# Selective state-space scan block followed by a top-2 mixture of experts

A Trainium2 kernel in raw Bass, and a series of changes to it. Each change is traced through the code, then its result is given.

Each engine runs its own program, and counted semaphores order them; several start above zero so that the first trips pass. The scan takes 32 steps, 16 states for each of two token halves. The tensor engine broadcasts B and C rows into pairs of PSUM banks, the scalar engine copies B into `bsb` and forms decays in `da`, GpSimd multiplies into `dbu`, and the vector engine scans, multiplies by C and leaves products that the tensor engine sums into `y`; `bsb`, `da`, `dbu` and `h` are rings of four slots. The gated, normalised rows are then scattered to expert slots in DRAM. Eight experts run in turn with operands split into high and low parts, three matmuls per product, and the results are gathered from and scattered to `out`.

## The inputs

The reference program's inputs, by name, type and shape:

~~~text
x: float32 [4, 256, 256]
ctx_1024: float32 [4, 256, 128]
L0_xattn_in_proj_w: float32 [256, 128]
L0_xattn_conv_w: float32 [256, 4]
L0_xattn_conv_b: float32 [256]
L0_xattn_x_proj_w: float32 [40, 256]
L0_xattn_dt_proj_w: float32 [256, 8]
L0_xattn_dt_proj_b: float32 [256]
L0_xattn_A_log: float32 [256, 16]
L0_xattn_D: float32 [256]
L0_ffn_Wg: float32 [256, 8]
L0_ffn_w1: float32 [8, 256, 1024]
L0_ffn_w2: float32 [8, 1024, 256]
~~~

## The kernel

This version passes the check below. Parts that the changes do not touch are left out, as marked.

~~~python
from contextlib import ExitStack
import numpy as np
import concourse.bass as bass
from concourse import mybir
F32 = mybir.dt.float32
F32R = mybir.dt.float32r
BF16 = mybir.dt.bfloat16
U32 = mybir.dt.uint32
ALU = mybir.AluOpType
ACT = mybir.ActivationFunctionType
AX = mybir.AxisListType
P = 128
B, L, DM = 4, 256, 256
DC = 128
DI, DS, TAPS, DR = 256, 16, 4, 8
EC = DI // P
T = B * L
TILES = T // P
HALVES = 2
HT = T // HALVES
HTILES = HT // P
HB = B // HALVES
NE, TOPK, DFF = 8, 2, 1024
CAP = (5 * T * TOPK // NE + 3) // 4
SLOTS = NE * CAP
ET = (CAP + P - 1) // P
EROWS = [min(P, CAP - t * P) for t in range(ET)]
FC = DFF // P
KC = DM // P
ROW = DM + 2
DROPPED = 8192.0
EPS = 1e-5
CB, DTB, DSK, ALOG, NCH = 0, 1, 2, 3, 3 + DS
CID, CTRI, CDST = 0, P, 2 * P
CIOTA = CDST + TILES
NCONST = CIOTA + NE
BC = 2 * DS
XPC = 3 * BC + DR
WP = 4
FP = FC // WP
RING = 4
SUMS = 2
AHEAD = RING + 1
PROJ, DELTA, ZTURN, TURN, LOGIT, COUNT = 4, 6, 9, 2, 4, 9
W1_LATER = 4
SILU = RING + 1
def halves(hb):
    return slice(hb * HT, (hb + 1) * HT)
def build(nc, x, ctx_t, inproj_t, xproj_t, dtproj_t, conv_w, chan, wg, w1, w2, consts, slot_numbers, sel,
          out):
    xe_dram = nc.dram_tensor("expert_rows", [SLOTS, ROW], F32, kind="Internal").ap()
    with ExitStack() as ctx:
        def alloc(stack, name, shape, dt=F32):
            return stack.enter_context(nc.sbuf_tensor(name, shape, dt))
        def sb(name, shape, dt=F32):
            return alloc(ctx, name, shape, dt)
# ... lines 57 to 102 left out
        def sm(name, shape, dt=F32):
            return alloc(scan_mem, name, shape, dt)
# ... lines 105 to 140 left out
        ps = ctx.enter_context(nc.psum_tensor("ps", [P, 8, HT], F32))
        y = ps[:, 0:2, :].rearrange("p b (t e) -> p (b t) e", e=DI)
        WORK, CBANK, BBANK = 2, 4, 6
        PBANK, DBANK = [BBANK, WORK], [WORK, WORK + 1, WORK + 1, WORK]
        s = {n: ctx.enter_context(nc.semaphore(n)) for n in (
            "ctx_in0 ctx_in1 inp_in x_in small_in sel_in w1_in w2_in xe_in fill_made xe_filled "
            "z_stats z_rstd z_scale zs_done zt_psum zt_done wg_psum wg_done "
            "cw_in ch_in cw_done conv_psum u_done xp_psum dtlo_done hi_done stack_done "
            "dt_psum sp_abs sp_exp sp_relu sp_sum sp_ln delta_done du_done a_exp a_done "
            "b_psum first_dbu b_done c_psum da_done scan_done dbu_done mult_done ysum_done "
            "y_half y_used x1_done ln_var ln_rstd ln_scale xn_done xt_psum xt_done lg_psum lg_done top_sub top_exp "
            "multi_done pos_psum pos_done gates_done slots_done scattered0 scattered1 takes_done numbers_in meta_in "
            "w1hi_done w1lo_done w2hi_done w2lo_done xet_psum xthi_done xtlo_done meta_done "
            "h_psum hthi_done htlo_done o_psum o_done r_psum so_far_set so_far_in r_done res_out x1_out dve_step").split()}
        block = ctx.enter_context(nc.Block())
        @block.sync
        def _(sp):
            sp.dma_start(inps, inproj_t).then_inc(s["inp_in"], 16)
            for hb in range(HALVES):
                sp.dma_start(ctxs[:, halves(hb)], ctx_t[:, halves(hb)]).then_inc(s[f"ctx_in{hb}"], 16)
            sp.dma_start(xnat[:], x).then_inc(s["x_in"], 16)
            sp.dma_start(cst[:], consts).then_inc(s["small_in"], 16)
            sp.dma_start(dtps[3 * BC:3 * BC + DR, :], dtproj_t).then_inc(s["small_in"], 16)
            sp.dma_start(wgs[:], wg).then_inc(s["small_in"], 16)
            sp.dma_start(sels[:], sel).then_inc(s["sel_in"], 16)
            sp.wait_ge(s["fill_made"], 1)
            sp.dma_start(xe_dram.rearrange("(t p) r -> p t r", p=P),
                         fill[:, None, :].to_broadcast([P, SLOTS // P, ROW])).then_inc(s["xe_filled"], 16)
            sp.wait_ge(s["delta_done"], EC * HALVES)
            sp.dma_start(w1raw[:], w1[0]).then_inc(s["w1_in"], 16)
            sp.wait_ge(s["zt_psum"], TILES // 2)
            sp.dma_start(w2raw[:], w2[0]).then_inc(s["w2_in"], 16)
            def rows_in(e):
                sp.dma_start(xe[:, 0:2, :], xe_dram[e * CAP:e * CAP + 2 * P].rearrange("(t p) r -> p t r", p=P)).then_inc(s["xe_in"], 16)
                sp.dma_start(xe[0:EROWS[2], 2, :], xe_dram[e * CAP + 2 * P:(e + 1) * CAP]).then_inc(s["xe_in"], 16)
            sp.dma_start(numbers[:], slot_numbers).then_inc(s["numbers_in"], 16)
            sp.wait_ge(s["scattered0"], 16 * HTILES * TOPK)
            rows_in(0)
            for hb in range(HALVES):
                sp.wait_ge(s["x1_done"], 2 * hb + 2)
                sp.dma_start(out[halves(hb)].rearrange("(t p) d -> p t d", p=P),
                             x1[:, hb * HTILES:(hb + 1) * HTILES, :]).then_inc(s["x1_out"], 16)
            for e in range(1, NE):
                if e == 1:
                    sp.wait_ge(s["scattered1"], 16 * HTILES * TOPK)
                    sp.dma_start(meta0[:, 0:2, :], xe_dram[0:2 * P, DM:ROW].rearrange("(t p) r -> p t r", p=P)
                                 ).then_inc(s["meta_in"], 16)
                    sp.dma_start(meta0[0:EROWS[2], 2, :], xe_dram[2 * P:CAP, DM:ROW]
                                 ).then_inc(s["meta_in"], 16)
                sp.wait_ge(s["xet_psum"], e - 1 + KC)
                if e > 1:
                    sp.wait_ge(s["meta_done"], 2 * e)
                rows_in(e)
                sp.wait_ge(s["w1hi_done"], WP * e)
                sp.wait_ge(s["w1lo_done"], WP * e)
                sp.wait_ge(s["h_psum"], FC * (e - 1) + W1_LATER)
                sp.dma_start(w1raw[:], w1[e]).then_inc(s["w1_in"], 16)
                sp.wait_ge(s["w2hi_done"], WP * e)
                sp.wait_ge(s["w2lo_done"], WP * e)
                sp.dma_start(w2raw[:], w2[e]).then_inc(s["w2_in"], 16)
            sp.wait_ge(s["x1_out"], 16 * HALVES)
            sp.wait_ge(s["res_out"], 16 * NE * ET)
        @block.gpsimd
        def _(pool):
            nc.gpsimd.memset(onesf[:], 1.0)
            nc.gpsimd.memset(ones[:], 1.0)
            nc.gpsimd.memset(nhalf[:], -0.5)
            nc.gpsimd.memset(fill[:, 0:DM + 1], 0.0)
            nc.gpsimd.memset(fill[:, DM + 1:ROW], DROPPED).then_inc(s["fill_made"], 1)
            pool.sem_inc(s["dbu_done"], RING + 1)
            pool.wait_ge(s["z_stats"], 1)
            pool.wait_ge(s["fill_made"], 1)
            nc.gpsimd.tensor_tensor(rz[:], vz[:], nhalf[:], ALU.pow).then_inc(s["z_rstd"], 1)
            def max_plus_exp(hb):
                for c in range(EC):
                    pool.wait_ge(s["sp_relu"], hb * EC + c + 1)
                    pool.wait_ge(s["sp_exp"], hb * EC + c + 1)
                    nc.gpsimd.tensor_tensor(spr[hb][:, c, :], spr[hb][:, c, :], spe[hb][:, c, :], ALU.add
                                            ).then_inc(s["sp_sum"], 1)
            def delta_u(hb, chunks):
                for c in chunks:
                    pool.wait_ge(s["delta_done"], EC * hb + c + 1)
                    nc.gpsimd.tensor_tensor(du[:, c, halves(hb)], delta[:, c, halves(hb)],
                                            u[:, c, halves(hb)], ALU.mult).then_inc(s["du_done"], 1)
            def step(hb, g, r):
                pool.wait_ge(s["b_done"], g + 1)
                pool.wait_ge(s["scan_done"], g + 1)
                nc.gpsimd.tensor_tensor(dbu[r][:], du[:, :, halves(hb)],
                                        bsb[r][:, None, :].to_broadcast([P, EC, HT]), ALU.mult
                                        ).then_inc(s["dbu_done"], 1)
            def steps(hb, lo, hi):
                with pool.Fori(lo, hi) as i:
                    for r in range(RING):
                        step(hb, RING * i + r, r)
            def row_rstd(hb):
                tiles = slice(hb * HTILES, (hb + 1) * HTILES)
                pool.wait_ge(s["ln_var"], hb + 1)
                nc.gpsimd.tensor_tensor(rx[:, tiles], vx[:, tiles], nhalf[:, tiles], ALU.pow
                                        ).then_inc(s["ln_rstd"], 1)
            def send(hb):
                pool.wait_ge(s["gates_done"], hb + 1)
                pool.wait_ge(s["slots_done"], hb + 1)
                for j in range(hb * HTILES, (hb + 1) * HTILES):
                    pool.wait_ge(s["xn_done"], j + 1)
                    for k in range(TOPK):
                        nc.gpsimd.indirect_dma_start(
                            xe_dram, bass.IndirectOffsetOnAxis(ap=sloti[:, j, k:k + 1], axis=0),
                            xrow[:, j, k, :], None, bounds_check=SLOTS - 1, oob_is_err=False
                        ).then_inc(s[f"scattered{hb}"], 16)
            max_plus_exp(0)
            delta_u(0, [0])
            pool.wait_ge(s["du_done"], EC)
            for g in range(1, RING):
                step(0, g, g)
            steps(0, 1, 3)
            max_plus_exp(1)
            steps(0, 3, 4)
            delta_u(1, range(EC))
            pool.wait_ge(s["du_done"], EC * HALVES)
            steps(1, 4, 6)
            row_rstd(0)
            steps(1, 6, 8)
            pool.wait_ge(s["xe_filled"], 16)
            send(0)
            row_rstd(1)
            pool.wait_ge(s["xe_in"], 32)
            send(1)
            def low_w2(e, m):
                fs = slice(m * FP, (m + 1) * FP)
                pool.wait_ge(s["w2hi_done"], WP * e + m + 1)
                nc.gpsimd.tensor_tensor(w2lo[:, fs, :], w2raw[:, fs, :], w2hi[:, fs, :].bitcast(F32),
                                        ALU.subtract).then_inc(s["w2lo_done"], 1)
            def fetch(e):
                pool.wait_ge(s["meta_done"], 2 * (e + 1))
                if e >= 1:
                    pool.wait_ge(s["res_out"], 16 * ET * e)
                for t in range(ET):
                    nc.gpsimd.indirect_dma_start(
                        so_far[0:EROWS[t], t, :], None, out,
                        bass.IndirectOffsetOnAxis(ap=dst[0:EROWS[t], e * ET + t, :], axis=0),
                        bounds_check=T - 1, oob_is_err=False).then_inc(s["so_far_in"], 16)
            def send_results(e):
                for t in range(ET):
                    pool.wait_ge(s["r_done"], ET * e + t + 1)
                    nc.gpsimd.indirect_dma_start(
                        out, bass.IndirectOffsetOnAxis(ap=dst[0:EROWS[t], e * ET + t, :], axis=0),
                        eo[0:EROWS[t], t, :], None, bounds_check=T - 1, oob_is_err=False
                    ).then_inc(s["res_out"], 16)
            pool.wait_ge(s["xthi_done"], KC)
            nc.gpsimd.memset(so_far[:], 0.0).then_inc(s["so_far_set"], 1)
            pool.wait_ge(s["so_far_set"], 1)
            pool.wait_ge(s["x1_out"], 16 * HALVES)
            for e in range(NE):
                pool.wait_ge(s["w2_in"], 16 * (e + 1))
                for m in range(WP // 2 if e == NE - 1 else WP):
                    low_w2(e, m)
# ... lines 297 to 301 left out
        def _(act):
            act.dma_start(cwb, conv_w[None, :, :].to_broadcast([P, TAPS, DI])).then_inc(s["cw_in"], 16)
            act.dma_start(ch[:], chan).then_inc(s["ch_in"], 16)
            act.dma_start(xps[:], xproj_t).then_inc(s["small_in"], 16)
            def conv_silu(hb):
                for c in range(EC):
                    act.wait_ge(s["conv_psum"], hb * EC + c + 1)
                    nc.scalar.activation(u[:, c, halves(hb)], ps[:, WORK + c, :], ACT.Silu,
                                         bias=ch[:, c, CB:CB + 1]).then_inc(s["u_done"], 1)
            def parts(hb):
                act.wait_ge(s["xp_psum"], hb + 1)
                nc.scalar.activation(dtlo[3 * BC:3 * BC + DR, halves(hb)],
                                     ps[3 * BC:3 * BC + DR, PBANK[hb], :], ACT.Copy
                                     ).then_inc(s["dtlo_done"], 1)
                if hb:
                    act.wait_ge(s["stack_done"], hb)
                    nc.scalar.activation(rest[:], ps[0:3 * BC, PBANK[hb], :], ACT.Copy)
                nc.scalar.activation(stack[:, halves(hb)], ps[0:3 * BC, PBANK[hb], :], ACT.Copy
                                     ).then_inc(s["hi_done"], 1)
            def z_silu(tiles):
                for j in tiles:
                    ins = nc.scalar.activation(zs[:, j, :], xnat[:, j, :], ACT.Silu,
                                               bias=nmz[:, j:j + 1], scale=rz[:, j:j + 1])
                ins.then_inc(s["zs_done"], 1)
# ... lines 326 to 337 left out
            def logs(hb):
                for c in range(EC):
                    act.wait_ge(s["sp_exp"], hb * EC + c + 1)
                    nc.scalar.activation(spl[hb][:, c, :], spe[hb][:, c, :], ACT.Ln, bias=1.0
                                         ).then_inc(s["sp_ln"], 1)
# ... lines 343 to 350 left out
            logs(0)
            def z_turned(m):
                act.wait_ge(s["zt_psum"], m + 1)
                nc.scalar.activation(zst[:, 2 * m:2 * m + 2, :],
                                     ps[:, WORK + m % 2, :].rearrange("p (j d) -> p j d", j=2), ACT.Copy
                                     ).then_inc(s["zt_done"], 1)
            def b_copy(g):
                act.wait_ge(s["b_psum"], g + 1)
                act.wait_ge(s["dbu_done"], g + 1)
                if g == RING:
                    act.wait_ge(s["first_dbu"], 1)
                nc.scalar.activation(bsb[g % RING][:], ps[:, BBANK + g % SUMS, :], ACT.Copy
                                     ).then_inc(s["b_done"], 1)
            copied = [0]
            def b_copies(last):
                while copied[0] <= min(last, HALVES * DS - 1):
                    b_copy(copied[0])
                    copied[0] += 1
            def decay(g):
                hb, n = g // DS, g % DS
                act.wait_ge(s["scan_done"], g + 1)
                for c in range(EC):
                    if n == 0:
                        act.wait_ge(s["delta_done"], EC * hb + c + 1)
                    nc.scalar.activation(
                        da[g % RING][:, c, :].rearrange("p (b l) -> p b l", b=HB)[:, :, 1:L],
                        delta[:, c, halves(hb)].rearrange("p (b l) -> p b l", b=HB)[:, :, 1:L],
                        ACT.Exp, scale=anegs[:, c, n:n + 1]).then_inc(s["da_done"], 1)
            def x1_turned(hb, m):
                act.wait_ge(s["xt_psum"], 2 * hb + m + 1)
                nc.scalar.activation(xnt[:, :, m * 2 * P:(m + 1) * 2 * P],
                                     ps[:, WORK + m, :].rearrange("p (c t) -> p c t", c=KC),
                                     ACT.Copy).then_inc(s["xt_done"], 1)
# ... lines 384 to 388 left out
            def counts_out(hb):
                act.wait_ge(s["pos_psum"], hb + 1)
                nc.scalar.activation(cum[:], ps[:, WORK, 0:HTILES * NE].rearrange("p (t e) -> p t e", e=NE),
                                     ACT.Copy).then_inc(s["pos_done"], 1)
            def normalise(j):
                act.wait_ge(s["ln_scale"], j // HTILES + 1)
                nc.scalar.activation(xrow[:, j, :, 0:DM],
                                     x1[:, j:j + 1, :].to_broadcast([P, TOPK, DM]), ACT.Identity,
                                     bias=nmx[:, j:j + 1], scale=rx[:, j:j + 1]).then_inc(s["xn_done"], 1)
            def top_exp(hb):
                act.wait_ge(s["top_sub"], hb + 1)
                tiles = slice(hb * HTILES, (hb + 1) * HTILES)
                nc.scalar.activation(etop[:, tiles, :], etop[:, tiles, :], ACT.Exp).then_inc(s["top_exp"], 1)
            def split_w1(e, m):
                cols = slice(m * FP * P, (m + 1) * FP * P)
                act.wait_ge(s["w1_in"], 16 * (e + 1))
                act.wait_ge(s["h_psum"], FC * e)
                nc.scalar.activation(w1hi[:, :, cols], w1raw[:, :, cols], ACT.Copy
                                     ).then_inc(s["w1hi_done"], 1)
            act.wait_ge(s["a_done"], 2)
            for g in range(HALVES * DS):
                if g == 0:
                    b_copies(0)
                decay(g)
                b_copies(g + 2)
                if g == HALVES * DS - 2:
                    z_silu(range(HTILES, TILES))
                if g == SILU:
                    conv_silu(1)
                    b_copies(g + 3)
                    z_silu(range(2, HTILES))
                n = g - RING
                if n == PROJ:
                    parts(1)
                if n in (DELTA, DELTA + 1):
                    exps(1, n - DELTA)
                if n == DELTA + 1:
                    b_copies(g + 3)
                    logs(1)
                if n in (ZTURN, ZTURN + 1):
                    z_turned(n - ZTURN)
                n -= DS
                if n in (TURN, TURN + 1):
                    x1_turned(0, n - TURN)
                if n in (LOGIT, LOGIT + 1):
                    logits_out(0, n - LOGIT)
                if n == COUNT:
                    counts_out(0)
                if LOGIT + 2 <= n < LOGIT + 2 + HTILES:
# ... lines 438 to 452 left out
            def split_w2(e, m):
                fs = slice(m * FP, (m + 1) * FP)
                act.wait_ge(s["w2_in"], 16 * (e + 1))
                act.wait_ge(s["o_psum"], e)
                nc.scalar.activation(w2hi[:, fs, :], w2raw[:, fs, :], ACT.Copy).then_inc(s["w2hi_done"], 1)
            def rows_hi(e):
                act.wait_ge(s["xet_psum"], e + KC)
                nc.scalar.activation(xthi[:, :, bass.ds(e * CAP, CAP)], ps[:, 6:8, 0:CAP], ACT.Copy
                                     ).then_inc(s["xthi_done"], 1)
            def hidden_hi(e, f):
                act.wait_ge(s["h_psum"], e * FC + f + 1)
                nc.scalar.activation(hthi[:, f, :], ps[:, f % 4, 0:CAP], ACT.Relu).then_inc(s["hthi_done"], 1)
            def expert(e, first, last):
                for f in range(FC):
                    hidden_hi(e, f)
                    if f < WP:
                        split_w2(e, f)
                if not last:
                    rows_hi(e + 1)
                    for m in range(WP):
                        split_w1(e + 1, m)
                if last:
                    for c in range(KC):
                        act.wait_ge(s["o_psum"], NE + c)
                        nc.scalar.activation(eot[:, c, :], ps[:, 4 + c, 0:CAP], ACT.Copy
                                             ).then_inc(s["o_done"], 1)
                else:
                    act.wait_ge(s["o_psum"], e + 1)
                    nc.scalar.activation(eot[:], ps[:, 4:6, 0:CAP], ACT.Copy).then_inc(s["o_done"], 1)
            for c in range(KC):
                act.wait_ge(s["xet_psum"], c + 1)
                nc.scalar.activation(xthi[:, c, 0:CAP], ps[:, 6 + c, 0:CAP], ACT.Copy
                                     ).then_inc(s["xthi_done"], 1)
# ... lines 486 to 490 left out
        def _(pe):
            pe.sem_inc(s["ysum_done"], SUMS)
            pe.wait_ge(s["fill_made"], 1)
            def keep_clock(n, bank):
                for _ in range(n):
                    nc.tensor.matmul(ps[:, bank, 0:P], onesf[:], onesf[:], start=True, stop=True)
            keep_clock(11, BBANK + 1)
            def conv(hb, c):
                acc = ps[:, WORK + c, :].rearrange("p (b l) -> p b l", b=HB)
                src = ctxs[:, halves(hb)].rearrange("p (b l) -> p b l", b=HB)
                for k in range(TAPS):
                    ins = nc.tensor.matmul(acc[:, :, k:L], cwb[:, TAPS - 1 - k, c * P:(c + 1) * P],
                                           src[:, :, 0:L - k], start=(k == 0), stop=(k == TAPS - 1),
                                           skip_group_check=True)
                ins.then_inc(s["conv_psum"], 1)
# ... lines 506 to 523 left out
            def b_cast(hb, g, n, par):
                if not isinstance(g, int) or g >= SUMS:
                    pe.wait_ge(s["b_done"], g - SUMS + 1)
                nc.tensor.matmul(ps[:, BBANK + par, :], sels[:, bass.ds(n * P, P)], stack[:, halves(hb)],
                                 start=True, stop=True).then_inc(s["b_psum"], 1)
            def c_cast(hb, g, n, par):
                pe.wait_ge(s["mult_done"], RING + g - SUMS + 1)
                nc.tensor.matmul(ps[:, CBANK + par, :], sels[:, bass.ds((DS + n) * P, P)],
                                 stack[:, halves(hb)], start=True, stop=True).then_inc(s["c_psum"], 1)
            def add_state(g, par, tiles, last):
# ... lines 534 to 538 left out
                return ins
            def state_sum(g, par, last=False):
                add_state(g, par, range(HTILES), last).then_inc(s["ysum_done"], 1)
            def turn_x1(hb, m):
                pe.wait_ge(s["x1_done"], 2 * hb + m + 1)
# ... lines 544 to 560 left out
            def counts(hb):
# ... lines 562 to 568 left out
                for j in range(hb * HTILES):
                    last = nc.tensor.matmul(before, ones[:], multi[:, j:j + 1, :].to_broadcast([P, HTILES, NE]),
                                            start=False, stop=False, skip_group_check=True)
                last.then_inc(s["pos_psum"], 1)
            pe.wait_ge(s["ctx_in0"], 16)
            pe.wait_ge(s["cw_done"], 1)
# ... lines 575 to 584 left out
            def open_sums(hb):
                for t in range(HTILES):
                    for c in range(EC):
                        nc.tensor.matmul(y[:, t, c * P:(c + 1) * P],
                                         u[:, c, hb * HT + t * P:hb * HT + (t + 1) * P], diagd[:, c, :],
                                         start=(t % 2 == 0 and c == 0), stop=False, skip_group_check=True)
            def step(hb, n, par):
                g = hb * DS + n
                for cast, lead in ((c_cast, 1), (b_cast, AHEAD)):
                    if not isinstance(n, int) or n + lead < DS:
                        cast(hb, g + lead, n + lead, (par + lead) % SUMS)
                    elif hb + 1 < HALVES:
                        cast(hb + 1, g + lead, n + lead - DS, (par + lead) % SUMS)
                if not isinstance(n, int) or n > 0 or hb > 0:
                    if isinstance(n, int) and n == 0:
                        state_sum(g - 1, 1 - par, last=True)
                    else:
                        state_sum(g - 1, 1 - par)
# ... lines 603 to 606 left out
            c_cast(0, 0, 0, 0)
            pe.wait_ge(s["ctx_in1"], 16)
            pe.wait_ge(s["sp_relu"], 1)
            conv(1, 0)
            b_cast(0, 2, 2, 0)
            pe.wait_ge(s["sp_relu"], EC)
            conv(1, 1)
            pe.wait_ge(s["a_done"], 2)
            pe.wait_ge(s["wg_done"], 1)
            open_sums(0)
            for n in range(3, AHEAD):
                b_cast(0, n, n, n % SUMS)
            for n in range(ZTURN):
                step(0, n, n % 2)
                if n == PROJ:
                    x_proj(1)
                if n in (DELTA, DELTA + 1):
                    if n == DELTA + 1:
                        pe.wait_ge(s["hi_done"], 2)
                    dt_proj(1, n - DELTA)
# ... lines 627 to 674 left out
            logits(1, 1)
            pe.wait_ge(s["b_done"], HALVES * DS)
            pe.wait_ge(s["xe_in"], 32)
            for c in range(KC):
# ... lines 679 to 687 left out
            pe.wait_ge(s["pos_done"], 2)
            def split_mm(out_, hi_a, lo_a, hi_b, lo_b, start, stop):
                nc.tensor.matmul(out_, hi_a, hi_b, start=start, stop=False)
                nc.tensor.matmul(out_, hi_a, lo_b, start=False, stop=False)
                return nc.tensor.matmul(out_, lo_a, hi_b, start=False, stop=stop)
            def turn_rows(e):
                pe.wait_ge(s["xe_in"], 32 * (e + 1))
                for c in range(KC):
                    for t in range(ET):
                        ins = nc.tensor.transpose(ps[:, 6 + c, t * P:t * P + EROWS[t]],
                                                  xe[0:EROWS[t], t, c * P:(c + 1) * P],
                                                  cst[0:EROWS[t], CID:CID + EROWS[t]])
                ins.then_inc(s["xet_psum"], 1)
            def turn_results(e, chunks=range(KC)):
                for t in range(ET):
                    for c in chunks:
                        ins = nc.tensor.transpose(
                            ps[0:EROWS[t], 6 + t // 2, (t % 2) * DM + c * P:(t % 2) * DM + (c + 1) * P],
                            eot[:, c, t * P:t * P + EROWS[t]], ident)
                return ins
            def expert(e, first, last):
                slots = bass.ds(e * CAP, CAP)
                def hidden_part(f, c):
                    fs = slice(f * P, (f + 1) * P)
                    return split_mm(ps[:, f % 4, 0:CAP], w1hi[:, c, fs], w1lo[:, c, fs],
                                    xthi[:, c, slots], xtlo[:, c, slots], c == 0, c == KC - 1)
                if first:
                    for c in range(KC):
                        pe.wait_ge(s["xthi_done"], c + 1)
                        pe.wait_ge(s["xtlo_done"], c + 1)
                        for f in range(4):
                            if c == 0 and f % FP == 0:
                                pe.wait_ge(s["w1lo_done"], f // FP + 1)
                            ins = hidden_part(f, c)
                            if c == KC - 1:
                                ins.then_inc(s["h_psum"], 1)
                else:
                    pe.wait_ge(s["xthi_done"], e + KC)
                    pe.wait_ge(s["xtlo_done"], e + KC)
                for f in range(4 if first else 0, FC):
                    if f % FP == 0:
                        pe.wait_ge(s["w1hi_done"], WP * e + f // FP + 1)
                        pe.wait_ge(s["w1lo_done"], WP * e + f // FP + 1)
                    if f >= 4:
                        pe.wait_ge(s["htlo_done"], e * FC + f - 3)
                    for c in range(KC):
                        ins = hidden_part(f, c)
                    ins.then_inc(s["h_psum"], 1)
                    if f == 1 and not first:
                        pe.wait_ge(s["o_done"], e)
                        turn_results(e - 1).then_inc(s["r_psum"], 1)
                if not last and not first:
                    pe.wait_ge(s["r_done"], ET * e)
                    turn_rows(e + 1)
                def out_part(f, c):
                    cs = slice(c * P, (c + 1) * P)
                    return split_mm(ps[:, 4 + c, 0:CAP], w2hi[:, f, cs], w2lo[:, f, cs],
                                    hthi[:, f, :], htlo[:, f, :], f == 0, f == FC - 1)
                for c in range(KC if last else 1):
                    for f in range(FC):
                        if first and f == 4:
                            turn_rows(1)
                        if f % FP == 0:
                            pe.wait_ge(s["w2hi_done"], WP * e + f // FP + 1)
                            pe.wait_ge(s["w2lo_done"], WP * e + f // FP + 1)
                        pe.wait_ge(s["htlo_done"], e * FC + f + 1)
                        if last:
                            ins = out_part(f, c)
                        else:
                            for cc in range(KC):
                                ins = out_part(f, cc)
                    ins.then_inc(s["o_psum"], 1)
            for c in range(KC):
                for t in range(HTILES):
                    pe.wait_ge(s["takes_done"], t + 1)
                    pe.wait_ge(s["xn_done"], HTILES + t + 1)
                    ins = nc.tensor.matmul(ps[:, 6 + c, 0:CAP], xrow[:, HTILES + t, 0, c * P:(c + 1) * P],
                                           takes[:, t, :], start=False, stop=(t == HTILES - 1),
                                           skip_group_check=True)
                ins.then_inc(s["xet_psum"], 1)
            expert(0, True, False)
            with pe.Fori(1, NE - 1) as e:
                expert(e, False, False)
            expert(NE - 1, False, True)
            pe.wait_ge(s["r_done"], ET * (NE - 1))
            for c in range(KC):
                pe.wait_ge(s["o_done"], NE + c)
                ins = turn_results(NE - 1, [c])
            ins.then_inc(s["r_psum"], 1)
        @block.vector
        def _(dve):
            linked = [0]
            def link(ins):
                linked[0] += 1
                ins.then_inc(s["dve_step"], 1)
                dve.wait_ge(s["dve_step"], linked[0])
            dve.wait_ge(s["inp_in"], 16)
            dve.wait_ge(s["cw_in"], 16)
# ... lines 786 to 797 left out
            link(ins)
            nc.vector.tensor_scalar(vz[:], mvz[:, :, 1], EPS, None, ALU.add).then_inc(s["z_stats"], 1)
            dve.wait_ge(s["z_rstd"], 1)
            nc.vector.scalar_tensor_tensor(out=nmz[:], in0=mvz[:, :, 0], scalar=-1.0, in1=rz[:],
                                           op0=ALU.mult, op1=ALU.mult).then_inc(s["z_scale"], 1)
            dve.wait_ge(s["wg_psum"], 1)
            nc.vector.scalar_tensor_tensor(
                out=wgs[:], in0=ps[:, 0:1, 0:NE].to_broadcast([P, KC, NE]), scalar=-1.0 / DM, in1=wgs[:],
                op0=ALU.mult, op1=ALU.add).then_inc(s["wg_done"], 1)
            def parts(hb):
                cols = halves(hb)
                dve.wait_ge(s["hi_done"], hb + 1)
                bc = rest[:] if hb else ps[0:3 * BC, PBANK[hb], :]
                link(nc.vector.tensor_tensor(rest[:], bc, stack[:, cols], ALU.subtract))
                nc.vector.tensor_copy(stack[BC:2 * BC, cols], rest[BC:2 * BC, :])
                link(nc.vector.tensor_copy(stack[2 * BC:3 * BC, cols], rest[2 * BC:3 * BC, :]))
                nc.vector.tensor_tensor(stack[2 * BC:3 * BC, cols], rest[2 * BC:3 * BC, :],
                                        stack[2 * BC:3 * BC, cols], ALU.subtract
                                        ).then_inc(s["stack_done"], 1)
            def softplus(hb):
                for c in range(EC):
                    dve.wait_ge(s["sp_exp"], hb * EC + c + 1)
                    ins = nc.vector.tensor_scalar(delta[:, c, halves(hb)], spe[hb][:, c, :], 1.0, -1.0,
                                                  ALU.add, ALU.add)
                link(ins)
                for c in range(EC):
                    d = delta[:, c, halves(hb)]
                    dve.wait_ge(s["sp_sum"], hb * EC + c + 1)
                    ins = nc.vector.tensor_tensor(d, spr[hb][:, c, :], d, ALU.subtract)
                link(ins)
                for c in range(EC):
                    d = delta[:, c, halves(hb)]
                    dve.wait_ge(s["sp_ln"], hb * EC + c + 1)
                    nc.vector.tensor_tensor(d, spl[hb][:, c, :], d, ALU.add).then_inc(s["delta_done"], 1)
# ... lines 832 to 844 left out
            dve.wait_ge(s["a_exp"], 1)
            nc.vector.tensor_scalar(anegs[:], anegs[:], -1.0, None, ALU.mult).then_inc(s["a_done"], 1)
            softplus(0)
            def scan(g, r):
                dve.wait_ge(s["mult_done"], g + 1)
                dve.wait_ge(s["da_done"], EC * (g + 1))
                dve.wait_ge(s["dbu_done"], g + RING + 1)
                nc.vector.tensor_tensor_scan(h[r][:].rearrange("p c t -> p (c t)"),
                                             da[r][:].rearrange("p c t -> p (c t)"),
                                             dbu[r][:].rearrange("p c t -> p (c t)"), 0.0,
                                             ALU.mult, ALU.add).then_inc(s["scan_done"], 1)
            def mult(g, r):
                dve.wait_ge(s["scan_done"], g + RING + 1)
                dve.wait_ge(s["c_psum"], g + 1)
                dve.wait_ge(s["ysum_done"], g + 1)
                bank = CBANK + r % SUMS
                nc.vector.tensor_tensor(hc[r % SUMS][:], h[r][:],
                                        ps[:, bank:bank + 1, :].to_broadcast([P, EC, HT]),
                                        ALU.mult).then_inc(s["mult_done"], 1)
            def step(g, r):
                scan(g + 1, (r + 1) % RING)
                mult(g, r)
            def steps(lo, hi):
                with dve.Fori(lo, hi) as i:
                    for r in range(RING):
                        step(RING * i + r, r)
            def gate_y(hb, m):
                tiles = slice(hb * HTILES + 2 * m, hb * HTILES + 2 * m + 2)
                return nc.vector.tensor_tensor(x1[:, tiles, :], y[:, 2 * m:2 * m + 2, :], zst[:, tiles, :],
                                               ALU.mult)
            def add_x(hb, m):
                tiles = slice(hb * HTILES + 2 * m, hb * HTILES + 2 * m + 2)
                nc.vector.tensor_tensor(x1[:, tiles, :], x1[:, tiles, :], xnat[:, tiles, :], ALU.add
                                        ).then_inc(s["x1_done"], 1)
# ... lines 879 to 937 left out
            def low_w1(e, m):
                cols = slice(m * FP * P, (m + 1) * FP * P)
                dve.wait_ge(s["w1hi_done"], WP * e + m + 1)
                nc.vector.tensor_tensor(w1lo[:, :, cols], w1raw[:, :, cols], w1hi[:, :, cols].bitcast(F32),
                                        ALU.subtract).then_inc(s["w1lo_done"], 1)
            dve.wait_ge(s["delta_done"], EC)
            nc.vector.tensor_tensor(du[:, 1, halves(0)], delta[:, 1, halves(0)], u[:, 1, halves(0)],
                                    ALU.mult).then_inc(s["du_done"], 1)
            dve.wait_ge(s["du_done"], EC)
            dve.wait_ge(s["b_done"], 1)
            nc.vector.tensor_tensor(dbu[0][:], du[:, :, halves(0)],
                                    bsb[0][:, None, :].to_broadcast([P, EC, HT]), ALU.mult
                                    ).then_inc(s["first_dbu"], 1)
            dve.wait_ge(s["first_dbu"], 1)
            scan(0, 0)
            steps(0, 2)
            parts(1)
            steps(2, 3)
            softplus(1)
            steps(3, 4)
            step(DS, 0)
            dve.wait_ge(s["ysum_done"], DS + SUMS)
            dve.wait_ge(s["zt_done"], 2)
            gate_y(0, 0)
            gate_y(0, 1).then_inc(s["y_used"], 1)
            step(DS + 1, 1)
            dve.wait_ge(s["y_used"], 1)
            add_x(0, 0)
            add_x(0, 1)
# ... lines 967 to 988 left out
            place(1)
            def metas(e, first):
                if first:
                    dve.wait_ge(s["meta_in"], 32)
# ... lines 993 to 1003 left out
                nc.vector.tensor_tensor(xtlo[:, :, slots], ps[:, 6:8, 0:CAP], xthi[:, :, slots].bitcast(F32),
                                        ALU.subtract).then_inc(s["xtlo_done"], 1)
            def hidden_lo(e, f):
                dve.wait_ge(s["hthi_done"], e * FC + f + 1)
                nc.vector.scalar_tensor_tensor(out=htlo[:, f, :], in0=ps[:, f % 4, 0:CAP], scalar=0.0,
                                               in1=hthi[:, f, :].bitcast(F32), op0=ALU.max,
                                               op1=ALU.subtract).then_inc(s["htlo_done"], 1)
            def gated_rows(e):
                dve.wait_ge(s["r_psum"], e + 1)
                dve.wait_ge(s["so_far_in"], 16 * ET * (e + 1))
                for t in range(ET):
                    rows = slice(0, EROWS[t])
                    nc.vector.scalar_tensor_tensor(
                        out=eo[rows, t, :], in0=ps[rows, 6 + t // 2, (t % 2) * DM:(t % 2 + 1) * DM],
                        scalar=gates[rows, bass.ds(e * ET + t, 1), 0], in1=so_far[rows, t, :],
                        op0=ALU.mult, op1=ALU.add).then_inc(s["r_done"], 1)
            def expert(e, first, last):
                for f in range(FC):
                    hidden_lo(e, f)
                    if f == 3 and not first:
                        gated_rows(e - 1)
                    if last and f in (5, 6):
                        m = WP // 2 + f - 5
                        fs = slice(m * FP, (m + 1) * FP)
                        dve.wait_ge(s["w2hi_done"], WP * e + m + 1)
                        dve.wait_ge(s["w2lo_done"], WP * e + m)
                        nc.vector.tensor_tensor(w2lo[:, fs, :], w2raw[:, fs, :], w2hi[:, fs, :].bitcast(F32),
                                                ALU.subtract).then_inc(s["w2lo_done"], 1)
                if first:
                    metas(0, True)
                if not last:
                    metas(e + 1, False)
                    rows_lo(e + 1)
                    for m in range(WP):
                        low_w1(e + 1, m)
# ... lines 1039 to 1041 left out
            for t in range(HTILES):
                nc.vector.tensor_scalar(takes[:, t, :], numbers[:], key[:, t:t + 1], None, ALU.is_equal
                                        ).then_inc(s["takes_done"], 1)
            for m in range(WP):
                low_w1(0, m)
# ... lines 1047 to 1055 left out
def kernel(x, ctx_1024, L0_xattn_in_proj_w, L0_xattn_conv_w, L0_xattn_conv_b, L0_xattn_x_proj_w,
# ... lines 1057 to 1061 left out
    def by_chunk(a):
        a = np.asarray(a)
        return a.reshape(a.shape[0] // P, P, -1).transpose(1, 0, 2)
# ... lines 1065 to 1093 left out
    for name, a in arrays.items():
        a = np.ascontiguousarray(a)
        feed["in_" + name] = a
        ins[name] = nc.dram_tensor("in_" + name, a.shape, mybir.dt.from_np(a.dtype), kind="ExternalInput").ap()
    out = nc.dram_tensor("out", [T, DM], F32, kind="ExternalOutput").ap()
# ... lines 1099 to 1102 left out
~~~

## The check

Each version is built for the chip and then run in the instruction-level simulator with its race detector on. The run must end, and the outputs must be finite and agree with the reference within bounds. A version can fail by a data race (a PSUM bank conflict among them), a semaphore race, a deadlock, NaN or inf, wrong values, a read of memory that it has not written, or a refusal by the build. The simulator fills memory that was never written with NaN and refuses most reads of bytes that still belong to an earlier tile.

## Change 1, to the kernel above

~~~diff
--- before.py
+++ after.py
@@ -151,7 +151,7 @@
             "y_half y_used x1_done ln_var ln_rstd ln_scale xn_done xt_psum xt_done lg_psum lg_done top_sub top_exp "
             "multi_done pos_psum pos_done gates_done slots_done scattered0 scattered1 takes_done numbers_in meta_in "
             "w1hi_done w1lo_done w2hi_done w2lo_done xet_psum xthi_done xtlo_done meta_done "
-            "h_psum hthi_done htlo_done o_psum o_done r_psum so_far_set so_far_in r_done res_out x1_out dve_step").split()}
+            "h_psum hthi_done htlo_done o_psum o_done r_psum so_far_set so_far_in0 so_far_in1 so_far_in2 r_done res_out x1_out dve_step").split()}
         block = ctx.enter_context(nc.Block())
         @block.sync
         def _(sp):
@@ -207,12 +207,12 @@
             nc.gpsimd.memset(nhalf[:], -0.5)
             nc.gpsimd.memset(fill[:, 0:DM + 1], 0.0)
             nc.gpsimd.memset(fill[:, DM + 1:ROW], DROPPED).then_inc(s["fill_made"], 1)
-            pool.sem_inc(s["dbu_done"], RING + 1)
+            pool.sem_inc(s["dbu_done"], RING + 2)
             pool.wait_ge(s["z_stats"], 1)
             pool.wait_ge(s["fill_made"], 1)
             nc.gpsimd.tensor_tensor(rz[:], vz[:], nhalf[:], ALU.pow).then_inc(s["z_rstd"], 1)
-            def max_plus_exp(hb):
-                for c in range(EC):
+            def max_plus_exp(hb, chunks):
+                for c in chunks:
                     pool.wait_ge(s["sp_relu"], hb * EC + c + 1)
                     pool.wait_ge(s["sp_exp"], hb * EC + c + 1)
                     nc.gpsimd.tensor_tensor(spr[hb][:, c, :], spr[hb][:, c, :], spe[hb][:, c, :], ALU.add
@@ -247,14 +247,16 @@
                             xe_dram, bass.IndirectOffsetOnAxis(ap=sloti[:, j, k:k + 1], axis=0),
                             xrow[:, j, k, :], None, bounds_check=SLOTS - 1, oob_is_err=False
                         ).then_inc(s[f"scattered{hb}"], 16)
-            max_plus_exp(0)
+            max_plus_exp(0, range(EC))
             delta_u(0, [0])
             pool.wait_ge(s["du_done"], EC)
-            for g in range(1, RING):
+            for g in range(2, RING):
                 step(0, g, g)
             steps(0, 1, 3)
-            max_plus_exp(1)
-            steps(0, 3, 4)
+            for g in range(3 * RING, DS):
+                step(0, g, g % RING)
+                if g - 3 * RING < EC:
+                    max_plus_exp(1, [g - 3 * RING])
             delta_u(1, range(EC))
             pool.wait_ge(s["du_done"], EC * HALVES)
             steps(1, 4, 6)
@@ -278,7 +280,7 @@
                     nc.gpsimd.indirect_dma_start(
                         so_far[0:EROWS[t], t, :], None, out,
                         bass.IndirectOffsetOnAxis(ap=dst[0:EROWS[t], e * ET + t, :], axis=0),
-                        bounds_check=T - 1, oob_is_err=False).then_inc(s["so_far_in"], 16)
+                        bounds_check=T - 1, oob_is_err=False).then_inc(s[f"so_far_in{t}"], 16)
             def send_results(e):
                 for t in range(ET):
                     pool.wait_ge(s["r_done"], ET * e + t + 1)
@@ -357,8 +359,8 @@
             def b_copy(g):
                 act.wait_ge(s["b_psum"], g + 1)
                 act.wait_ge(s["dbu_done"], g + 1)
-                if g == RING:
-                    act.wait_ge(s["first_dbu"], 1)
+                if RING <= g < RING + 2:
+                    act.wait_ge(s["first_dbu"], g - RING + 1)
                 nc.scalar.activation(bsb[g % RING][:], ps[:, BBANK + g % SUMS, :], ACT.Copy
                                      ).then_inc(s["b_done"], 1)
             copied = [0]
@@ -410,13 +412,14 @@
                 if g == 0:
                     b_copies(0)
                 decay(g)
-                b_copies(g + 2)
+                b_copies(g + (1 if g == 1 else 2))
                 if g == HALVES * DS - 2:
                     z_silu(range(HTILES, TILES))
                 if g == SILU:
                     conv_silu(1)
                     b_copies(g + 3)
                     z_silu(range(2, HTILES))
+                    b_copies(g + 4)
                 n = g - RING
                 if n == PROJ:
                     parts(1)
@@ -425,6 +428,7 @@
                 if n == DELTA + 1:
                     b_copies(g + 3)
                     logs(1)
+                    b_copies(g + 4)
                 if n in (ZTURN, ZTURN + 1):
                     z_turned(n - ZTURN)
                 n -= DS
@@ -613,8 +617,9 @@
             conv(1, 1)
             pe.wait_ge(s["a_done"], 2)
             pe.wait_ge(s["wg_done"], 1)
+            b_cast(0, 3, 3, 1)
             open_sums(0)
-            for n in range(3, AHEAD):
+            for n in range(4, AHEAD):
                 b_cast(0, n, n, n % SUMS)
             for n in range(ZTURN):
                 step(0, n, n % 2)
@@ -944,16 +949,23 @@
             nc.vector.tensor_tensor(du[:, 1, halves(0)], delta[:, 1, halves(0)], u[:, 1, halves(0)],
                                     ALU.mult).then_inc(s["du_done"], 1)
             dve.wait_ge(s["du_done"], EC)
-            dve.wait_ge(s["b_done"], 1)
-            nc.vector.tensor_tensor(dbu[0][:], du[:, :, halves(0)],
-                                    bsb[0][:, None, :].to_broadcast([P, EC, HT]), ALU.mult
-                                    ).then_inc(s["first_dbu"], 1)
-            dve.wait_ge(s["first_dbu"], 1)
-            scan(0, 0)
-            steps(0, 2)
+            for g in range(2):
+                dve.wait_ge(s["b_done"], g + 1)
+                nc.vector.tensor_tensor(dbu[g][:], du[:, :, halves(0)],
+                                        bsb[g][:, None, :].to_broadcast([P, EC, HT]), ALU.mult
+                                        ).then_inc(s["first_dbu"], 1)
+                dve.wait_ge(s["first_dbu"], g + 1)
+                scan(g, g)
+            mult(0, 0)
+            for r in range(1, RING):
+                step(r, r)
+            steps(1, 2)
             parts(1)
-            steps(2, 3)
+            for g in range(2 * RING, 11):
+                step(g, g % RING)
             softplus(1)
+            for g in range(11, 3 * RING):
+                step(g, g % RING)
             steps(3, 4)
             step(DS, 0)
             dve.wait_ge(s["ysum_done"], DS + SUMS)
@@ -1010,8 +1022,8 @@
                                                op1=ALU.subtract).then_inc(s["htlo_done"], 1)
             def gated_rows(e):
                 dve.wait_ge(s["r_psum"], e + 1)
-                dve.wait_ge(s["so_far_in"], 16 * ET * (e + 1))
                 for t in range(ET):
+                    dve.wait_ge(s[f"so_far_in{t}"], 16 * (e + 1))
                     rows = slice(0, EROWS[t])
                     nc.vector.scalar_tensor_tensor(
                         out=eo[rows, t, :], in0=ps[rows, 6 + t // 2, (t % 2) * DM:(t % 2 + 1) * DM],
~~~

The change computes dbu[1] on the vector engine, moves several b_copies, b_cast, max_plus_exp and softplus(1) calls, and gives each so_far tile its own semaphore. Two things are to be checked: whether every bsb and dbu slot is reused only after its reader finishes, given dbu_done's new starting count and first_dbu, and whether the waits around softplus(1), max_plus_exp, logs(1) and b_copies form no cycle.

`b_copy(g)` writes `bsb[g % RING]`, and the multiply into `dbu` of step g reads it. `dbu_done` now starts at 6 and GpSimd's first product is step 2, so product k brings it to k + 5. `b_copy(g)` waits for g + 1, which from g = 6 is product g - 4, the slot's last reader. For g = 4 and 5 the start count covers that wait, and `first_dbu` at 1 and 2 names the vector engine's products 0 and 1. `scan(g)` waits for g + 5, product g; scans 0 and 1 follow `first_dbu`. GpSimd refills `dbu[0]` at `scan_done` 5, which is scan 0 as `mult` counts.

`softplus(1)` follows vector step 10. Its `sp_sum` counts need products 12 and 13, hence `b_copy(13)`, which precedes `exps(1, 1)`, and scan 9. `logs(1)` stands behind `b_copy(14)`, which needs product 10 and the cast of `step(0, 9)`, whose `c_cast` asks for mult 8. `b_copy(15)` stands behind `logs(1)` and needs product 11 and mult 9. Every scan and mult named precedes `softplus(1)`, so these waits close no cycle.

Verdict: it passes the check.

Result: the version passed the check.

## Change 2, on top of change 1

This one passes the check and is taken as given; a later change starts from it.

~~~diff
--- before.py
+++ after.py
@@ -41,9 +41,9 @@
 RING = 4
 SUMS = 2
 AHEAD = RING + 1
-PROJ, DELTA, ZTURN, TURN, LOGIT, COUNT = 4, 6, 9, 2, 4, 9
+PROJ, DELTA, ZTURN, TURN, LOGIT, COUNT = 3, 6, 9, 2, 4, 9
 W1_LATER = 4
-SILU = RING + 1
+SILU = RING + 0
 def halves(hb):
     return slice(hb * HT, (hb + 1) * HT)
 def build(nc, x, ctx_t, inproj_t, xproj_t, dtproj_t, conv_w, chan, wg, w1, w2, consts, slot_numbers, sel,
~~~

## Change 3, to the kernel above

~~~diff
--- before.py
+++ after.py
@@ -425,6 +425,7 @@
                 if n == DELTA + 1:
                     b_copies(g + 3)
                     logs(1)
+                    b_copies(g + 4)
                 if n in (ZTURN, ZTURN + 1):
                     z_turned(n - ZTURN)
                 n -= DS
@@ -739,41 +740,34 @@
                 if not last and not first:
                     pe.wait_ge(s["r_done"], ET * e)
                     turn_rows(e + 1)
-                def out_part(f, c):
-                    cs = slice(c * P, (c + 1) * P)
-                    return split_mm(ps[:, 4 + c, 0:CAP], w2hi[:, f, cs], w2lo[:, f, cs],
-                                    hthi[:, f, :], htlo[:, f, :], f == 0, f == FC - 1)
-                for c in range(KC if last else 1):
-                    for f in range(FC):
-                        if first and f == 4:
-                            turn_rows(1)
-                        if f % FP == 0:
-                            pe.wait_ge(s["w2hi_done"], WP * e + f // FP + 1)
-                            pe.wait_ge(s["w2lo_done"], WP * e + f // FP + 1)
-                        pe.wait_ge(s["htlo_done"], e * FC + f + 1)
-                        if last:
-                            ins = out_part(f, c)
-                        else:
-                            for cc in range(KC):
-                                ins = out_part(f, cc)
-                    ins.then_inc(s["o_psum"], 1)
-            for c in range(KC):
-                for t in range(HTILES):
-                    pe.wait_ge(s["takes_done"], t + 1)
-                    pe.wait_ge(s["xn_done"], HTILES + t + 1)
+                if not first:
+                    pe.wait_ge(s["o_done"], e)
+                for f in range(FC):
+                    if first and f == 4:
+                        turn_rows(1)
+                    if f % FP == 0:
+                        pe.wait_ge(s["w2hi_done"], WP * e + f // FP + 1)
+                        pe.wait_ge(s["w2lo_done"], WP * e + f // FP + 1)
+                    pe.wait_ge(s["htlo_done"], e * FC + f + 1)
+                    for c in range(KC):
+                        cs = slice(c * P, (c + 1) * P)
+                        ins = split_mm(ps[:, 4 + c, 0:CAP], w2hi[:, f, cs], w2lo[:, f, cs],
+                                       hthi[:, f, :], htlo[:, f, :], f == 0, f == FC - 1)
+                ins.then_inc(s["o_psum"], 1)
+            for t in range(HTILES):
+                pe.wait_ge(s["takes_done"], t + 1)
+                pe.wait_ge(s["xn_done"], HTILES + t + 1)
+                for c in range(KC):
                     ins = nc.tensor.matmul(ps[:, 6 + c, 0:CAP], xrow[:, HTILES + t, 0, c * P:(c + 1) * P],
                                            takes[:, t, :], start=False, stop=(t == HTILES - 1),
                                            skip_group_check=True)
-                ins.then_inc(s["xet_psum"], 1)
+            ins.then_inc(s["xet_psum"], 1)
             expert(0, True, False)
             with pe.Fori(1, NE - 1) as e:
                 expert(e, False, False)
             expert(NE - 1, False, True)
             pe.wait_ge(s["r_done"], ET * (NE - 1))
-            for c in range(KC):
-                pe.wait_ge(s["o_done"], NE + c)
-                ins = turn_results(NE - 1, [c])
-            ins.then_inc(s["r_psum"], 1)
+            turn_results(NE - 1)
         @block.vector
         def _(dve):
             linked = [0]
~~~

The change adds a b_copies(g + 4) after logs(1), merges the output and takes loops over chunks with one increment each, and replaces the final per-chunk turn_results with one call. Two things are to be checked: whether xet_psum and o_psum reach every count that their waiters name, and whether the final turn_results follows the copies into eot and brings r_psum to what gated_rows awaits.

The scalar engine copies `xthi[:, c, 0:CAP]` behind `act.wait_ge(s["xet_psum"], c + 1)`, so its two copies name 1 and 2. The merged takes loop now ends in one `ins.then_inc(s["xet_psum"], 1)` outside both loops, and the count is 1. The first copy runs and `xthi_done` is 1. In `expert(0, True, False)` the tensor engine waits at c = 1 for `xthi_done` 2, while the second copy waits for `xet_psum` 2. The next increment is in `turn_rows(1)`, at `f == 4` of that same expert, behind the tensor engine's wait. The sync queue also stops at `e - 1 + KC`, which is 2, before `rows_in(1)`. The circle is closed.

`o_psum` falls short too: eight experts post one each, 8 in all, and the last copies name 8 and 9. The final `turn_results(NE - 1)` has as its last `o_done` wait a 7, so nothing orders it behind the last copies into `eot`, and it posts nothing: `r_psum` ends at 7 where `gated_rows(7)` awaits 8. All of this lies behind expert 0, so the `xet_psum` deadlock is met first.

Verdict: it deadlocks.

Result: the version deadlocked.

~~~text
DeadlockException: Deadlock detected!
simulate(): machine quiescent with 20 timeline(s) still parked — deadlock:
  core 0 I-1748: parked on SemWait { wait: SyncWait { sync_type: semaphore, id: 175, ant_name: Some("xthi_done"), wait_mode: sem_ge_imm, wait_value: Some(2), wait_reg: None }, receive_overhead_ns: 12 }
  core 0 I-2730: parked on SemWait { wait: SyncWait { sync_type: semaphore, id: 175, ant_name: Some("xthi_done"), wait_mode: sem_ge_imm, wait_value: Some(2), wait_reg: None }, receive_overhead_ns: 7 }
  core 0 I-2732: parked on DeviceAcquire { device: Engine { engine: DVE, component: WAIT_STAGE }, role: OTHER, parts: DeviceParts { mask: 65535, mode: 0 } }
  core 0 I-2734: parked on DeviceAcquire { device: Engine { engine: DVE, component: WAIT_STAGE }, role: OTHER, parts: DeviceParts { mask: 65535, mode: 0 } }
[cut]
~~~

## Change 4, on top of change 2

~~~diff
--- before.py
+++ after.py
@@ -41,7 +41,7 @@
 RING = 4
 SUMS = 2
 AHEAD = RING + 1
-PROJ, DELTA, ZTURN, TURN, LOGIT, COUNT = 3, 6, 9, 2, 4, 9
+PROJ, DELTA, ZTURN, TURN, LOGIT, COUNT = 4, 6, 9, 2, 4, 9
 W1_LATER = 4
 SILU = RING + 0
 def halves(hb):
~~~

The change raises PROJ from 3 to 4, so x_proj(1) and the scalar engine's parts(1) come one step later while SILU stays at RING. Two things are to be checked: whether parts(1) still delivers hi_done and stack_done before any wait that its own progress depends on, and whether x_proj(1) writes its bank of ps only after conv_silu(1) has read it.

The scalar engine runs `parts(1)` at g = 8, behind `decay(8)` and `b_copies(10)`. `decay(8)` waits for scan 4. `b_copy(10)` needs product 6 and the cast of `step(0, 5)`, whose `c_cast` asks for mult 4. `parts(1)` adds `xp_psum` 2, for `x_proj(1)` behind `step(0, 4)`, and `stack_done` 1, from the vector engine's `parts(0)`. The waits for `hi_done` 2 stand later: the tensor engine's after `step(0, 7)`, before `dt_proj(1, 1)`, and the vector engine's after `steps(1, 2)`, its step 7. Nothing that `parts(1)` needs lies behind either, and the vector engine then posts `stack_done` 2.

`PBANK[1]` is `WORK`, the bank from which `conv_silu(1)` reads chunk 0. At g = 4 the scalar engine issues `b_copies(6)`, `conv_silu(1)`, then `b_copies(7)`. `step(0, 4)` issues `b_cast(9)`, which waits for `b_done` 8, that is `b_copy(7)`. The Trainium skill, "TensorE: Matmul & The Clock Gate", states that the scalar engine is strict FIFO and that matmuls run in program order. `x_proj(1)`, issued behind that cast, therefore writes after `conv_silu(1)` has read.

Verdict: it passes the check.

Result: the version passed the check.
